# A change to a kernel

A Trainium2 kernel in Tile. Each change is traced through the code before it is run; then its result is given, and at the end why.

## The inputs

From the reference program:

~~~python
kernel_name = 'mk_sandwich_d2_jaxref_r8_4a3301'
~~~

The reference program's inputs, by name, type and shape:

~~~text
L0_attn_x: float32 [2, 1024, 128]
L0_attn_Wq: float32 [512, 128]
L0_attn_Wk: float32 [512, 128]
L0_attn_Wv: float32 [1024, 128]
L0_ffn_gate_w: float32 [8, 128]
L0_ffn_w1: float32 [8, 128, 128]
L0_ffn_b1: float32 [8, 128]
L0_ffn_w2: float32 [8, 128, 128]
L0_ffn_b2: float32 [8, 128]
L0_ffn_w3: float32 [8, 128, 128]
L0_ffn_b3: float32 [8, 128]
L0_ffn_sw1: float32 [256, 128]
L0_ffn_sw2: float32 [256, 128]
L0_ffn_sw3: float32 [128, 256]
L1_attn_Wq: float32 [128, 128]
L1_attn_bq: float32 [128]
L1_attn_Wk: float32 [128, 128]
L1_attn_bk: float32 [128]
L1_attn_Wv: float32 [128, 128]
L1_attn_bv: float32 [128]
L1_attn_Wo: float32 [128, 128]
L1_attn_bo: float32 [128]
L1_ffn_wqkv: float32 [2, 128, 1536]
L1_ffn_q_scale: float32 [2, 64]
L1_ffn_k_scale: float32 [2, 64]
L1_ffn_wo: float32 [2, 512, 128]
L1_ffn_ln_g: float32 [2, 128]
L1_ffn_ln_b: float32 [2, 128]
L1_ffn_w1: float32 [2, 128, 682]
L1_ffn_b1: float32 [2, 682]
L1_ffn_w2: float32 [2, 341, 128]
L1_ffn_b2: float32 [2, 128]
~~~

## The kernel

This version passes the check below. Parts that the changes do not touch are left out, as marked.

~~~python
from contextlib import ExitStack
from itertools import chain
import numpy as np
import concourse.bass as bass
import concourse.tile as tile
from concourse import mybir
from concourse._compat import with_exitstack
F32 = mybir.dt.float32
F32R = mybir.dt.float32r
F16 = mybir.dt.float16
BF16 = mybir.dt.bfloat16
I32 = mybir.dt.int32
# ... lines 13 to 15 left out
PSUM = bass.MemoryType.PSUM
ENGINES = [getattr(mybir.EngineType, n) for n in ("PE", "DVE", "Activation", "Pool")]
B, N, D = 2, 1024, 128
NT = N // 128
# ... lines 20 to 23 left out
class Core:
    def __init__(self, tc, A):
        self.tc, self.nc, self.A = tc, tc.nc, A
        self.last = {}
    def pool(self, name, bufs, side, **kw):
        return self.tc.tile_pool(name=name, bufs=bufs, side=side, reuse_waits="tile", **kw)
    def psum(self, name, bufs):
        return self.tc.tile_pool(name=name, bufs=bufs, space=PSUM, reuse_waits="tile")
    def f(self, ap):
        return ap.bitcast(F32)
    def mm3(self, out, lh, ll, rh, rl, start=True, stop=True, **kw):
        mm = self.nc.tensor.matmul
        mm(out, lh, rh, start=start, stop=False, **kw)
        mm(out, lh, rl, start=False, stop=False, **kw)
        mm(out, ll, rh, start=False, stop=stop, **kw)
# ... lines 39 to 46 left out
        for _ in range(3):
# ... lines 48 to 51 left out
    def exp_tables(self, after=None):
# ... lines 53 to 56 left out
    def ln_stats(self, pool, src, T=NT, newton=False):
        nc = self.nc
        st = pool.tile([128, T, 6], F32, name="ln_st")
        mv = pool.tile([128, T, 2], F32, name="ln_mv")
        for t in range(T):
            nc.vector.bn_stats(st[:, t, :], src(t))
            nc.vector.bn_aggr(mv[:, t, :], st[:, t, :])
        rs = pool.tile([128, T], F32, name="ln_rs")
        nc.vector.tensor_scalar(rs, mv[:, :, 1], EPS, None, ALU.add)
        if newton:
            return mv, self.rsqrt(pool, rs, T, EPS)
        rstd = pool.tile([128, T], F32, name="ln_rstd")
        nc.gpsimd.tensor_tensor(rstd, rs, self.nhalf[:, :T], ALU.pow)
        return mv, rstd
# ... lines 71 to 77 left out
    def ln_tokens(self, pool, src, name):
        mv, rstd = self.ln_stats(pool, lambda t: src[:, t, :])
        xn = pool.tile([128, NT, D], F32, name=name)
# ... lines 81 to 83 left out
    def ln_to(self, pool, dst, src, mv, rstd, scalar=False):
        if scalar:
            T = len(dst)
            nb = pool.tile([128, T], F32, name="ln_nb")
            self.nc.vector.scalar_tensor_tensor(nb, mv[:, :T, 0], -1.0, rstd[:, :T], ALU.mult, ALU.mult)
        for t, y in enumerate(dst):
            if scalar:
                self.nc.scalar.activation(y, src(t), AF.Identity, scale=rstd[:, t : t + 1], bias=nb[:, t : t + 1])
            else:
                self.ln_apply(y, src(t), mv, rstd, t)
# ... lines 94 to 98 left out
    def queue(self, f, *args):
        traced = self.nc.cur_bb.bb.instructions
        start = len(traced)
        r = self.behind(f, *args)
        for i in traced[start:]:
            if i.engine in ENGINES:
                self.last[i.engine] = i
        return r
    def add_ln_steps(self, pool, X, src, T, t0):
        mv, rstd = self.ln_stats(pool, src, T)
        yield
        y = pool.tile([128, T, D], F32, name="ln_y")
        self.ln_to(pool, [y[:, t, :] for t in range(T)], src, mv, rstd, True)
        yield
        self.nc.vector.tensor_tensor(X[:, t0 : t0 + T, :], X[:, t0 : t0 + T, :], y, ALU.add)
    def add_ln(self, pool, X, src, T=NT, t0=0, y=None, scalar=False):
        nc = self.nc
        mv, rstd = self.ln_stats(pool, src, T)
        if y is None:
            y = pool.tile([128, T, D], F32, name="ln_y")
        self.ln_to(pool, [y[:, t, :] for t in range(T)], src, mv, rstd, scalar)
        nc.vector.tensor_tensor(X[:, t0 : t0 + T, :], X[:, t0 : t0 + T, :], y, ALU.add)
    def split_r(self, hi, lo, src):
        a = self.nc.scalar.copy(hi, src)
        return a, self.nc.vector.tensor_tensor(lo, src, self.f(hi) if hi.dtype == F32R else hi, ALU.subtract)
    def transposed(self, ps_pool, xn, c):
        ps = ps_pool.tile([128, 512], F32, name="sm")
        for i in range(4):
            self.nc.tensor.transpose(ps[:, 128 * i : 128 * i + 128], xn[:, 4 * c + i, :], self.ident)
        return ps
    def split_T(self, pool, ps_pool, xn, name):
        h = pool.tile([128, N], F32R, name=name + "h")
        l = pool.tile([128, N], F32R, name=name + "l")
        for c in range(2):
            ps = self.transposed(ps_pool, xn, c)
            s = slice(512 * c, 512 * c + 512)
            self.split_r(h[:, s], l[:, s], ps)
        return h, l
def phase1(k, X):
    nc, A = k.nc, k.A
    H, R = 8, 64
    QSCALE = 16.0
    MSCALE = 64.0
    with ExitStack() as es:
        pool = lambda name, bufs: es.enter_context(k.pool(name, bufs, "left"))
        wp = pool("p1w", 1)
        xp = pool("p1x", 1)
# ... lines 146 to 151 left out
        ps_sm = k.ps_sm
        big = lambda: ps_big.tile([128, 2, 512], F32, name="big")
        flat = lambda ps: ps.rearrange("p a n -> p (a n)")
        w = tp.tile([128, 2, 512], F32, name="w")
        nc.sync.dma_start(w, A["t_wqk"])
        wqh = tp.tile([128, 2, 512], F16, name="wqh")
        wql = tp.tile([128, 2, 512], F16, name="wql")
        wv = tp.tile([128, H, D], F32, name="wv")
        wvh = wp.tile([128, H, D], F16, name="wvh")
        wvl = wp.tile([128, H, D], F16, name="wvl")
        V = [[wp.tile([128, NT, 2, D + 1], F16, name=f"V{i}{n}") for n in "hl"] for i in range(2)]
        mz = [wp.tile([128, 4, 128], F16, name=f"mz{i}") for i in range(2)]
        ones = wp.tile([128, 128], F16, name="ones")
        def scaled(hi, lo, src, scale):
            a = nc.scalar.activation(hi, src, AF.Copy, scale=scale)
            return a, nc.vector.scalar_tensor_tensor(lo, src, scale, hi, ALU.mult, ALU.subtract)
        S = {}
        def tokens(b):
            xn = tp.tile([128, NT, D], F32, name="xn")
            xTh, xTl = x2.tile([128, N], F16, name="xTh"), x2.tile([128, N], F16, name="xTl")
            for c in range(2):
                src = X[:, NT * b + 4 * c : NT * b + 4 * c + 4, :]
                mv, rstd = k.ln_stats(x2, lambda t: src[:, t, :], 4, False)
                yield
                k.ln_to(x2, [xn[:, 4 * c + t, :] for t in range(4)], lambda t: src[:, t, :], mv, rstd, scalar=b == 1)
                s = slice(512 * c, 512 * c + 512)
                yield
                hi, _ = k.split_r(xTh[:, s], xTl[:, s], k.transposed(ps_sm, xn, c))
                S["first"] = S.get("first", hi)
            S["x", b] = xTh, xTl
        def project(pair, which):
            b, a = pair // 4, pair % 4
            xTh, xTl = S["x", b]
            ps = big()
            ws = slice(128 * a, 128 * a + 128)
            for c in range(2):
                s = slice(512 * c, 512 * c + 512)
                k.mm3(ps[:, c, :], wqh[:, which, ws], wql[:, which, ws], xTh[:, s], xTl[:, s])
            n = "qk"[which]
            hi, lo = qp.tile([128, N], F16, name=n + "h"), qp.tile([128, N], F16, name=n + "l")
            S[n, pair] = hi, lo
            scaled(hi, lo, flat(ps), QSCALE / VSCALE)
        def values_of(pair, c):
            b, a = pair // 4, pair % 4
            xTh, xTl = S["x", b]
            vh, vl = V[pair % 2]
            ps = big().rearrange("p a (t n) -> p (a t) n", t=2)
            hs = slice(2 * a, 2 * a + 2)
            for i in range(4):
                ts = slice(512 * c + 128 * i, 512 * c + 128 * i + 128)
                k.mm3(ps[:, i, :], xTh[:, ts], xTl[:, ts], wvh[:, hs, :], wvl[:, hs, :])
            src = ps.rearrange("p t (e d) -> p t e d", e=2)
            s = slice(4 * c, 4 * c + 4)
            k.split_r(vh[:, s, :, :D], vl[:, s, :, :D], src)
        rows = (slice(0, 64), slice(64, 128))
        def maxima(n):
# ... lines 208 to 210 left out
            ps = big()
            for e, r in enumerate(rows):
# ... lines 213 to 215 left out
            S["red"] = nc.vector.tensor_reduce(S["n", u][:, i // 2, c, :], ps, AX.X, ALU.max, negate=True)
            if i == 7:
                negated(u)
        def negated(u):
            nm = S.pop(("n", u))
            nb = up.tile([128, 4, 2], F32, name="nb")
            nc.vector.tensor_tensor(nb, nm[:, :, 0, :], nm[:, :, 1, :], ALU.min)
            nc.vector.tensor_scalar(mz[u % 2][:, :, 0:128:64], nb, 1.0 / MSCALE, None, ALU.mult)
        def as_rows(u):
            z = mz[u % 2]
            ps = flat(big())[:, :512]
            for i in range(4):
                nc.tensor.matmul(ps[:, 128 * i : 128 * i + 128], z[:, i, :], k.ident16, start=True, stop=True)
            S["m", u] = up.tile([128, 512], F16, name="mrow")
            nc.scalar.copy(S["m", u], ps)
        def scores(n):
            u, j = n // 8, n % 8
            pair, c = u // 2, u % 2
            (qh, ql), (kh, kl), m = S["q", pair], S["k", pair], S["m", u]
            ks, qs = slice(128 * j, 128 * j + 128), slice(512 * c, 512 * c + 512)
            st = big()
            for i, (l, r) in enumerate(((kh, qh), (kh, ql), (kl, qh), (ones, m))):
                for e, d in enumerate(rows):
                    nc.tensor.matmul(
                        st[:, e, :], l[d, :] if i == 3 else l[d, ks], r[d, :] if i == 3 else r[d, qs], start=i == 0, stop=i == 3
                    )
            p = pp.tile([128, 2, 512], F32, name="p", bufs=3)
            S["exp"] = nc.scalar.activation(p, st, AF.Exp, scale=QSCALE**-2)
            hl = pp.tile([128, 2, 2, 512], F16, name="hl", bufs=18)
            nc.scalar.copy(hl[:, 0], p)
            S["lo"] = nc.gpsimd.tensor_tensor(hl[:, 1], p, hl[:, 0], ALU.subtract)
            S["p", n] = hl
        def values(n):
            u, i = n // 8, n % 8
            pair, c, e = u // 2, u % 2, i % 2
            t = 4 * c + i // 2
            vh, vl = V[pair % 2]
            S["u", n] = po = ps_u.tile([128, D + 1], F32, name="pu") if n % 2 else ps_sm.tile([128, D + 1], F32, name="sm")
            ts = slice(128 * (t % 4), 128 * (t % 4) + 128)
            for j in range(NT):
                hl = S["p", 8 * u + j]
                k.mm3(po, hl[:, 0, e, ts], hl[:, 1, e, ts], vh[:, j, e, :], vl[:, j, e, :], start=j == 0, stop=j == NT - 1)
        def accumulate(n):
            u, i = n // 8, n % 8
            pair, c, e = u // 2, u % 2, i % 2
            b, h, t = pair // 4, 2 * (pair % 4) + e, 4 * c + i // 2
            po = S.pop(("u", n))
            ri = up.tile([128, 1], F32, name="ri")
            nc.vector.reciprocal(ri, po[:, D : D + 1])
            acc = k.acc
            if h == 0:
                nc.vector.tensor_scalar(acc[:, t, :], po[:, :D], ri, None, ALU.mult)
            else:
                nc.vector.scalar_tensor_tensor(acc[:, t, :], po[:, :D], ri, acc[:, t, :], ALU.mult, ALU.add)
            if h == H - 1 and i == 7:
                args = X, lambda t: acc[:, 4 * c + t, :], 4, NT * b + 4 * c
# ... lines 272 to 278 stand in the diff
            nc.gpsimd.memset(mz[i], 0.0)
            nc.gpsimd.memset(V[i][0][:, :, :, D : D + 1], VSCALE)
            nc.gpsimd.memset(V[i][1][:, :, :, D : D + 1], 0.0)
        for _ in tokens(0):
            pass
        scaled(wqh, wql, w, VSCALE)
        with k.tc.issue_after(S["first"].ins):
            nc.scalar.dma_start(wv, A["t_wv"])
            k.rest(nc.scalar)
        yield "main"
        ps_big = es.enter_context(k.psum("p1b", 3))
        ps_u = es.enter_context(k.psum("p1u", 1))
        for i in range(2):
            project(0, i)
        done = 0
        ahead = 12
        lag = 9
        for m in range(steps + lag + 1):
            if m == 0:
                while done < 8:
                    k.queue(maxima, done)
                    done += 1
                k.queue(as_rows, 0)
                k.behind(scaled, wvh, wvl, wv, VSCALE)
            if m < steps:
                k.queue(scores, m)
            if m == 100:
                projecting.close()
            while done < min(steps, m + 1 + ahead):
                k.queue(maxima, done)
                done += 1
            if 0 <= m - lag - 1 < steps:
                k.queue(accumulate, m - lag - 1)
            if "finish" in S and m % 2:
                k.queue(next, S["finish"], None)
            if 0 <= m - lag < steps:
                k.queue(values, m - lag)
            if m % 8 == 4 and m + 4 < steps:
                k.queue(as_rows, m // 8 + 1)
            if m % 16 in (1, 3) and m // 16 + 1 < B * H // 2:
                k.queue(project, m // 16 + 1, m % 16 // 2)
            if m == 22:
                more = tokens(1)
            if m in (22, 26, 30, 36, 42):
                k.queue(next, more, None)
            if m in (2, 4):
# ... lines 325 to 338 stand in the diff
        gp = pool("p2g", 1)
        dp = es.enter_context(k.tc.tile_pool(name="p2d", bufs=2, space=bass.MemoryType.DRAM))
# ... lines 341 to 378 stand in the diff
            ps = ps_sm.tile([128, NT, E], F32, name="sm")
            for t in range(NT):
                nc.tensor.matmul(ps[:, t, :], xT[:, 128 * t : 128 * t + 128], gwT, start=True, stop=True)
            m = gp.tile([128, NT], F32, name="m")
            nc.vector.tensor_reduce(m, ps, AX.X, ALU.max)
# ... lines 384 to 389 stand in the diff
            nc.vector.tensor_reduce(m, ex, AX.X, ALU.add)
            ri = gp.tile([128, NT], F32, name="ri")
# ... lines 392 to 552 stand in the diff
    with ExitStack() as es:
        pool = lambda name, bufs: es.enter_context(k.pool(name, bufs, "left"))
        cp = pool("p3c", 1)
        xp = pool("p3x", 1)
        ps_sm = k.ps_sm
        work = lambda: xp.tile([128, NT, D], F32, name="work")
        causal = cp.tile([128, 2, 128], BF16, name="causal")
        nc.gpsimd.dma_start(causal, A["c_causal"])
        identb = cp.tile([128, 128], BF16, name="identb")
        nc.vector.tensor_copy(identb, k.ident)
        pick = cp.tile([128, 4], F32, name="pick")
        nc.sync.dma_start(pick, A["c_pick3"])
        bias = cp.tile([96, 2, G], F32, name="bias")
        nc.sync.dma_start(bias, A["t_bqk3"])
        scale = HD**-0.5
        nc.vector.tensor_scalar(bias[:, 0, :], bias[:, 0, :], scale, None, ALU.mult)
        bvo = cp.tile([128, 2, D], F32, name="bvo")
        for i, n in enumerate(("bv", "bo")):
            nc.sync.dma_start(bvo[:, i, :], A["L1_attn_" + n].partition_broadcast(128))
        wqk = {}
        for i, n in enumerate("qk"):
            w = work().rearrange("p t d -> p (t d)")[:, : G * 96].rearrange("p (g m) -> p g m", g=G)
            nc.sync.dma_start(w, A["t_wqk3"][:, i])
            h = cp.tile([128, G, 96], F32R, name=n + "wh")
            l = cp.tile([128, G, 96], F32R, name=n + "wl")
            if n == "q":
                nc.vector.tensor_scalar(w, w, scale, None, ALU.mult)
            k.split_r(h, l, w)
            wqk[n] = h, l
            yield
        wvo = {}
        for n in "vo":
            w = work()[:, 0, :]
            nc.sync.dma_start(w, A["L1_attn_W" + n])
            h = cp.tile([128, D], F32R, name=f"w{n}h")
            l = cp.tile([128, D], F32R, name=f"w{n}l")
            k.split_r(h, l, w)
            wvo[n] = h, l
            yield
        S = {}
        def tokens(b):
            Xb = X[:, NT * b : NT * b + NT, :]
            mv, rstd = k.ln_stats(xp, lambda t: Xb[:, t, :])
            yield
            xn = work()
            xTh = xp.tile([128, N], F32R, name="xTh")
            xTl = xp.tile([128, N], F32R, name="xTl")
            S["x", b] = xTh, xTl
            for c in range(2):
                for t in range(4 * c, 4 * c + 4):
                    k.ln_apply(xn[:, t, :], Xb[:, t, :], mv, rstd, t)
                yield
                ps = k.transposed(ps_sm, xn, c)
                s = slice(512 * c, 512 * c + 512)
                k.split_r(xTh[:, s], xTl[:, s], ps)
                yield
        yield from tokens(0)
        yield "main"
        wp = pool("p3w", 1)
# ... lines 612 to 619 left out
        def bank():
            turn[0] += 1
            other = turn[0] * 3 % 6 < 3 and not turn[1]
            return pz.tile([128, 512], F32, name="bankz") if other else pb.tile([128, 512], F32, name="bank")
        of = (vp, wp)
        V = [of[i].tile([128, NT, 16, HD + 1], F32, name=f"V{i}") for i in range(2)]
        V16 = [of[i].tile([128, NT, 16, 32], F16, name=f"W{i}") for i in range(2)]
        mx = wp.tile([128, G, NT, 32], F16, name="mx")
        nc.sync.dma_start(mx, A["c_mx3"])
        mx2 = wp.tile([128, 2, 4, 4], F16, name="mx2")
        ao = [k.acc, wp.tile([128, NT, D], F32, name="ao")]
# ... lines 631 to 634 left out
        def values_of(b):
            xTh, xTl = S["x", b]
            for c in range(2):
                ps = ps_sm.tile([128, 4, D], F32, name="sm")
                for i in range(4):
                    ts = slice(512 * c + 128 * i, 512 * c + 128 * i + 128)
                    k.mm3(ps[:, i, :], xTh[:, ts], xTl[:, ts], *wvo["v"])
                for i in range(4):
                    hd = lambda ap: ap.rearrange("p (h d) -> p h d", d=HD)
                    nc.vector.tensor_tensor(V[b][:, 4 * c + i, :, 0:HD], hd(ps[:, i, :]), hd(bvo[:, 0, :]), ALU.add)
                v, h = V[b][:, 4 * c : 4 * c + 4, :, 0:HD], V16[b][:, 4 * c : 4 * c + 4]
                nc.scalar.copy(h[:, :, :, 0:HD], v)
                nc.gpsimd.tensor_tensor(h[:, :, :, HD + 1 : 2 * HD + 1], v, h[:, :, :, 0:HD], ALU.subtract)
                yield
        def make(u, n):
            b, g = u // G, u % G
            xTh, xTl = S["x", b]
            wh, wl = wqk[n]
            i = 0 if n == "q" else 1
            stk = qp.tile([128, N], F16, name=n + "st", bufs=3 if n == "q" else 1)
            S["dma"] = nc.sync.dma_start(stk[96:128, :], A["c_rows3"][i, g])
            bc = bias[:, i, g : g + 1]
            lo = slice(32, 64) if n == "q" else slice(64, 96)
            for c in range(2):
                s = slice(512 * c, 512 * c + 512)
                ps = bank()
                k.mm3(ps[:96, :], wh[:, g, :], wl[:, g, :], xTh[:, s], xTl[:, s])
                nc.scalar.activation(stk[:96, s], ps[:96, :], AF.Identity, bias=bc)
                nc.vector.scalar_tensor_tensor(stk[lo, s], ps[lo, :], bc[lo, :], stk[lo, s], ALU.add, ALU.subtract)
            if n == "k":
                kz = qp.tile([128, 4, N], F16, name="kz")
                for a in range(4):
                    if u and a < 2:
                        S["kz"] = nc.gpsimd.tensor_scalar(kz[:, a, :], stk, pick[:, a : a + 1], None, ALU.mult)
                    else:
                        nc.vector.tensor_scalar(kz[:, a, :], stk, pick[:, a : a + 1], None, ALU.mult)
                stk = kz
            S[n, u] = stk
        units = []
        for t in range(NT):
            for e in range(t // 4 + 1):
                m = {1: 4, 2: 2}.get(t + 1 - 4 * e, 1)
                units += [(t, e, a, m) for a in range(0, 4, m)]
        def max_pass(u, i):
            t, e, a0, m = units[i]
# ... lines 680 to 704 left out
        def scores(n):
# ... lines 706 to 720 left out
            hl = None
            if n % 2 == 0:
                hl = pp.tile([128, 2, 4, 512], F16, name="hl", bufs=2)
# ... lines 724 to 726 left out
        def values(n):
# ... lines 728 to 733 left out
            pt, hl, s, w = S.pop(("p", n))
            parts = [(V[b], lambda a: pt[:, a, :w])]
            if hl is not None:
                parts = [(V16[b], lambda a, i=i: hl[:, i, a, :w]) for i in (1, 0)]
# ... lines 738 to 757 left out
            ps = ps_sm.tile([128, 4, 4, 32], F32, name="sm")
# ... lines 759 to 770 left out
        def finish(b, c):
            oh = op.tile([128, 512], F32R, name="oh", bufs=1)
            ol = op.tile([128, 512], F32R, name="ol", bufs=1)
            k.split_r(oh, ol, k.transposed(ps_sm, ao[b], c))
            ps = ps_sm.tile([128, 4, D], F32, name="sm")
            for i in range(4):
                ts = slice(128 * i, 128 * i + 128)
                k.mm3(ps[:, i, :], oh[:, ts], ol[:, ts], *wvo["o"])
            y = op.tile([128, 4, D], F32, name="y")
            nc.vector.tensor_tensor(y, ps, bvo[:, 1, :].unsqueeze(1).to_broadcast([128, 4, D]), ALU.add)
            k.add_ln(op, X, lambda t: y[:, t, :], 4, NT * b + 4 * c, y=y)
# ... lines 782 to 785 left out
        ahead = 12
        for n in "qk":
            make(0, n)
        done = 0
        later = chain(tokens(1), values_of(1))
# ... lines 791 to 814 left out
def phase4(k, X):
    nc, A = k.nc, k.A
    H, HD, HID = 8, 64, 341
    with ExitStack() as es:
        pool = lambda name, bufs: es.enter_context(k.pool(name, bufs, "right"))
        cp = pool("p4c", 1)
        ps_sm = k.ps_sm
# ... lines 822 to 832 left out
        F = [X[:, NT * b : NT * b + NT, :] for b in range(B)]
        def normalize(b):
            nc.sync.dma_start(kept[:, NT * b : NT * b + NT, :], F[b])
            mv, rstd = k.ln_stats(cp, lambda t: F[b][:, t, :])
# ... lines 837 to 842 left out
        def weights(l, own, work):
            def split(pool, name, shape, dt, src, **kw):
                w = work(shape)
                nc.sync.dma_start(w, src)
                if dt == F16:
                    nc.gpsimd.tensor_scalar(w, w, OSCALE, None, ALU.mult)
                h, lo = pool.tile(shape, dt, name=name + "h"), pool.tile(shape, dt, name=name + "l")
                nc.scalar.copy(h, w)
                nc.gpsimd.tensor_tensor(lo, w, k.f(h) if dt == F32R else h, ALU.subtract)
                return h, lo
# ... lines 853 to 865 left out
            w1 = split(own, "w1", [128, 6, D], F32R, A["t_f1"][l])
            yield
            w2 = split(own, "w2", [128, 3, D], F32R, A["t_f2"][l])
# ... lines 869 to 871 left out
        S = {}
# ... lines 873 to 901 left out
        for _ in normalize(1):
# ... lines 903 to 905 left out
        wp = pool("p4w", 1)
        sp = pool("p4s", 2)
        ps = [es.enter_context(k.psum(f"p4{n}", b)) for n, b in zip("xyz", (3, 3, 1))]
# ... lines 909 to 911 left out
            return ps[turn[0] // 3].tile([128, 512], F32, name="b1")
# ... lines 913 to 919 left out
        from_sm = lambda shape, dt: ps_sm.tile(shape, dt, name="sm")
# ... lines 921 to 928 left out
        K = [wp.tile([128, H, 192], F16, name=f"K{i}") for i in range(RK)]
        V = [wp.tile([128, H, HD + 1], F32, name=f"V{i}") for i in range(RV)]
# ... lines 931 to 956 left out
        def stage_a(i):
            l, b, t = where(i)
            wqh, wql, tab = W[l][0], W[l][1], W[l][9]
            hTh, hTl = S["h", l, b, t // 4]
            ts = slice(128 * (t % 4), 128 * (t % 4) + 128)
            rot = ep.tile([128, 2, H, HD], F32, name="rot")
            t2 = ep.tile([128, 2, H, HD], F32, name="t2")
            sq = sq_place
            for j in range(2):
                pj = bank("a")
                js = slice(512 * j, 512 * j + 512)
                k.mm3(pj, hTh[:, ts], hTl[:, ts], wqh[:, js], wql[:, js])
                pv = heads(pj)
                nc.scalar.activation(sq[:, j], pv, AF.Square)
                bc = lambda ap, m: ap.unsqueeze(1).to_broadcast([128, H, m])
                nc.vector.tensor_tensor(rot[:, j], pv, bc(tab[:, 2 * j, t, :], HD), ALU.mult)
                halves = lambda ap: ap.rearrange("p h (e d) -> p h e d", e=2)
                sin = tab[:, 2 * j + 1, t, :].rearrange("p (e d) -> p e d", e=2).unsqueeze(1).to_broadcast([128, H, 2, 32])
                nc.vector.tensor_tensor(halves(t2[:, j]), halves(pv)[:, :, ::-1, :], sin, ALU.mult)
            S["a", i] = rot, t2, sq
# ... lines 977 to 1024 left out
        def stage_b2(i):
# ... lines 1026 to 1028 left out
            ts = slice(128 * (t % 4), 128 * (t % 4) + 128)
# ... lines 1030 to 1041 left out
        def stage_c(i):
            l, b, t = where(i)
            k0 = i % RK
            Q, Qz = S["q", i]
            mk = mask0 if t == 0 else mask
            for g in range(2):
                pg = bank("c").rearrange("p (h n) -> p h n", h=4)
                nc.tensor.matmul(pg, identb, bc4(mk[:, 0, :]), start=True, stop=False)
                for h in range(4 * g, 4 * g + 4):
                    for w in range(2):
                        nc.tensor.matmul(
                            pg[64 * w : 64 * w + 64, h % 4, :],
                            Qz[:, h, 64 * w : 64 * w + 64],
                            K[k0][:, h, 64 * w : 64 * w + 128],
                            start=False,
                            stop=h % 4 == 3,
                            tile_position=(0, 64 * w),
                        )
                nc.vector.tensor_reduce(mz[i % 2][:, 4 * g : 4 * g + 4], pg, AX.X, ALU.max, negate=True)
            S["z", i] = mz[i % 2]
            if t < NT - 1:
                dst = Kc[b] if t == 3 else K[(i + 1) % RK][:, :, 0:64]
                if ENG["kc"] == "a":
                    keep(nc.scalar.activation(dst, K[k0][:, :, 128:192], AF.Copy, scale=fac[:, t : t + 1]))
                else:
                    keep(nc.vector.tensor_scalar(dst, K[k0][:, :, 128:192], fac[:, t : t + 1], None, ALU.mult))
# ... lines 1068 to 1073 left out
        def stage_d(i):
# ... lines 1075 to 1079 left out
            for g in range(2):
                st = bank("d").rearrange("p (h w n) -> p h w n", h=4, w=2)
                nc.tensor.matmul(st, identb, bc4(mk[:, 1, :]), start=True, stop=False)
                for j in range(4):
                    h = 4 * g + j
                    nc.tensor.matmul(st[:, j, :, :], pick[:, h, :], mT, start=False, stop=False)
                    for w in range(2):
                        kw = K[k0][:, h, 64 * w : 64 * w + 128]
# ... lines 1088 to 1129 left out
        def stage_g(l, b, t0, T, last):
# ... lines 1131 to 1135 left out
            def place(name, other):
# ... lines 1137 to 1139 left out
                return sp.tile([128, 512], F32, name=name, bufs=1)
# ... lines 1141 to 1146 left out
            mv, rstd = k.ln_stats(sp, lambda t: hc[:, t, :], T)
# ... lines 1148 to 1185 left out
            yT = place("hc", "sq")[:, :n]
# ... lines 1187 to 1192 left out
            if l == 1:
# ... lines 1194 to 1196 left out
                mv, rstd = k.ln_stats(sp, lambda t: F[b][:, t0 + t, :], T)
# ... lines 1198 to 1215 left out
        while i < 32 + late[-1] or gens:
            if i == 2:
                own = es.enter_context(k.pool("p4v", 1, "right"))
            if i == 12:
                gens.append(weights(1, own, lambda shape: ep.tile(shape, F32, name="t2")))
# ... lines 1221 to 1234 left out
            if 0 <= n < 32:
                l, b, t = where(n)
                if n in ENDS:
                    T = n - ([-1] + ENDS)[ENDS.index(n)]
# ... lines 1239 to 1241 left out
def tile_kernel(ctx: ExitStack, tc: tile.TileContext, A, out, first=1, last=4):
    nc = tc.nc
    k = Core(tc, A)
    const = ctx.enter_context(tc.tile_pool(name="const", bufs=1))
    X = const.tile([128, B * NT, D], F32, name="X")
    tokens = lambda t: A["L0_attn_x"].rearrange("b (t p) d -> p (b t) d", p=128)[:, t, :]
# ... lines 1248 to 1250 left out
    k.ident = const.tile([128, 128], F32, name="ident")
# ... lines 1252 to 1260 left out
    k.tri = const.tile([128, 8, 8], F32, name="tri")
    k.bsel = const.tile([128, 8], F32, name="bsel")
    k.acc = const.tile([128, NT, D], F32, name="acc")
    k.ps_sm = ctx.enter_context(tc.tile_pool(name="ps_sm", bufs=1, space=PSUM))
# ... lines 1265 to 1274 left out
    k.later = []
# ... lines 1276 to 1280 left out
    for i, g in enumerate(gens):
        while not ready[i]:
            prepare(i)
        def tick(*after):
            with ExitStack() as es:
                for ins in after:
                    es.enter_context(tc.issue_after(ins.ins))
                prepare(i + 1)
        k.tick = tick
        for _ in g:
# ... lines 1291 to 1297 left out
def consts():
# ... lines 1299 to 1301 left out
    bsel = np.zeros((128, 8), np.float32)
# ... lines 1303 to 1306 left out
    tri = np.tril(np.ones((8, 8), np.float32), -1)
# ... lines 1308 to 1310 left out
    rows = np.zeros((2, 4, 4, 8, N), np.float16)
# ... lines 1312 to 1370 left out
    w1 = a["L1_ffn_w1"].reshape(2, 128, 2, 341)
# ... lines 1372 to 1394 left out
~~~

## The check

Each version is built for the chip and then run in the instruction-level simulator with its race detector on. The run must end, and the outputs must be finite and agree with the reference within bounds. A version can fail by a data race, a semaphore race, a deadlock, NaN or inf, wrong values, a read of memory that it has not written, or a refusal by the build. The simulator fills memory that was never written with NaN and refuses most reads of bytes that still belong to an earlier tile. Tile gives a tile its slot at its first write; tiles of one tag take their slots in the order in which the code first writes them, while other ready work may be reordered; a deadlock over slots is found when the kernel is built.

## Change 1, to the kernel above

~~~diff
--- before.py
+++ after.py
@@ -272,7 +272,7 @@
                 if b == 0 or c == 0:
                     S["finish"] = k.add_ln_steps(xp, *args)
                 else:
-                    k.later.append(lambda pool: k.add_ln(pool, *args, scalar=True))
+                    k.later.append(lambda pool: k.add_ln_steps(pool, *args))
         steps = B * H // 2 * 16
         nc.gpsimd.memset(ones, MSCALE)
         for i in range(2):
@@ -325,14 +325,12 @@
                 k.queue(values_of, 0, m // 2 - 1)
             if m % 16 in (13, 15) and m // 16 + 1 < B * H // 2:
                 k.queue(values_of, m // 16 + 1, m % 16 // 2 - 6)
-            if m in (72, 76, 80, 84, 88, 92) or m >= 101 and m % 2 == 0:
+            if m in (72, 76, 82, 86, 92) or m >= 101 and m % 2 == 0:
                 k.queue(k.tick)
-def np_halves(w):
-    v = w.rearrange("p t d -> p (t d)")
-    return [v[:, 512 * i : 512 * i + 512].rearrange("p (t d) -> p t d", d=64) for i in range(2)]
 def phase2(k, X):
     nc, A = k.nc, k.A
     E = 8
+    WS = 64.0
     with ExitStack() as es:
         pool = lambda name, bufs: es.enter_context(k.pool(name, bufs, "right"))
         sp = pool("p2s", 1)
@@ -341,38 +339,42 @@
         ps_sm = k.ps_sm
         big = lambda: ps_big.tile([128, 2, 512], F32, name="big")
         flat = lambda ps: ps.rearrange("p a n -> p (a n)")
-        work = lambda: gp.tile([128, NT, 128], F32, name="work")
+        work = lambda **kw: gp.tile([128, NT, 128], F32, name="work", **kw)
         gb = sp.tile([128, 4 * E], F32, name="gb")
         nc.sync.dma_start(gb, A["t_gb"])
         gwT = gb[:, 0:E]
         b1 = lambda e: gb[:, E + e : E + e + 1]
-        b2 = lambda e: gb[:, 2 * E + e : 2 * E + e + 1]
+        bs = sp.tile([128, 2, E], F32, name="bs")
         W = {}
-        def load(pool, n, m, raw, split=nc.vector):
-            w = raw[:, :m, :]
+        def load(n, m):
+            w = work(bufs=2)[:, :m, :]
             nc.sync.dma_start(w, A["t_" + n])
-            yield
-            h, l = pool.tile([128, m, D], F32R, name=n + "h"), pool.tile([128, m, D], F32R, name=n + "l")
-            nc.scalar.copy(h, w)
-            split.tensor_tensor(l, w, k.f(h), ALU.subtract)
+            return n, m, w
+        def parts(n, m, w):
+            h, l = sp.tile([128, m, D], F16, name=n + "h"), sp.tile([128, m, D], F16, name=n + "l")
+            nc.scalar.activation(h, w, AF.Copy, scale=WS)
+            nc.vector.scalar_tensor_tensor(l, w, WS, h, ALU.mult, ALU.subtract)
             W[n] = h, l
         S = {}
         def tokens(b, xp):
             Xb = X[:, NT * b : NT * b + NT, :]
-            mv, rstd = k.ln_stats(gp, lambda t: Xb[:, t, :])
-            yield
-            xn = work()
-            xT = xp.tile([128, N], F32, name="xT")
-            xTh = xp.tile([128, N], F32R, name="xTh")
-            xTl = xp.tile([128, N], F32R, name="xTl")
-            S[b] = xT, xTh, xTl
-            k.ln_to(gp, [xn[:, t, :] for t in range(NT)], lambda t: Xb[:, t, :], mv, rstd, scalar=True)
-            yield
+            xn = work(bufs=2)
+            xT = gp.tile([128, N], F32, name="xT")
+            xTh, xTl = xp.tile([128, N], F16, name="xTh"), xp.tile([128, N], F16, name="xTl")
+            S[b] = [xT, xTh, xTl]
+            ln = []
+            for c in range(2):
+                ln.append(k.ln_stats(gp, lambda t: Xb[:, 4 * c + t, :], 4))
+                yield
+            for c in range(2):
+                ts = range(4 * c, 4 * c + 4)
+                k.ln_to(gp, [xn[:, t, :] for t in ts], lambda t: Xb[:, 4 * c + t, :], *ln[c], scalar=True)
+                yield
             for c in range(2):
                 s = slice(512 * c, 512 * c + 512)
                 ps = k.transposed(ps_sm, xn, c)
+                k.split_r(xTh[:, s], xTl[:, s], ps)
                 nc.scalar.copy(xT[:, s], ps)
-                k.split_r(xTh[:, s], xTl[:, s], xT[:, s])
                 yield
         def gates(b, xp):
             xT = S[b][0]
@@ -384,6 +386,7 @@
             bc = lambda ap: ap.unsqueeze(2).to_broadcast([128, NT, E])
             lg = gp.tile([128, NT, E], F32, name="lg")
             nc.vector.tensor_tensor(lg, ps, bc(m), ALU.subtract)
+            yield
             ex = gp.tile([128, NT, E], F32, name="ex")
             nc.scalar.activation(ex, lg, AF.Exp)
             yield
@@ -392,161 +395,201 @@
             nc.vector.reciprocal(ri, m)
             sc = gp.tile([128, NT, E], F32, name="sc")
             nc.vector.tensor_tensor(sc, ex, bc(ri), ALU.mult)
-            cmp, c2 = (work_.rearrange("p t (i e) -> p t i e", e=E) for work_ in np_halves(work()))
+            yield
+            cmp, c2 = (gp.tile([128, NT, E, E], F32, name=n) for n in ("cmp", "c2"))
             mine = sc.unsqueeze(3).to_broadcast([128, NT, E, E])
             other = sc.unsqueeze(2).to_broadcast([128, NT, E, E])
+            nc.vector.tensor_tensor(c2, other, mine, ALU.is_equal)
+            nc.gpsimd.tensor_tensor(c2, c2, k.tri.unsqueeze(1).to_broadcast([128, NT, E, E]), ALU.mult)
             nc.vector.tensor_tensor(cmp, other, mine, ALU.is_gt)
-            nc.vector.tensor_tensor(c2, other, mine, ALU.is_equal)
-            yield
-            nc.vector.tensor_tensor(c2, c2, k.tri.unsqueeze(1).to_broadcast([128, NT, E, E]), ALU.mult)
-            nc.vector.tensor_tensor(cmp, cmp, c2, ALU.add)
+            yield
+            nc.gpsimd.tensor_tensor(cmp, cmp, c2, ALU.add)
+            yield
             rank = gp.tile([128, NT, E], F32, name="rank")
             nc.vector.tensor_reduce(rank, cmp, AX.X, ALU.add)
-            rows = work()
-            nc.gpsimd.memset(rows, 0.0)
-            for o in (0, 32):
-                nc.vector.tensor_scalar(rows[:, :, o : o + E], rank, 1.5, None, ALU.is_lt)
-            nc.vector.tensor_tensor(rows[:, :, 64 : 64 + E], sc, rows[:, :, 0:E], ALU.mult)
-            yield
-            rT = xp.tile([128, N], F32R, name="rT")
-            sT = gp.tile([128, N], F32, name="sT")
+            rows = gp.tile([128, NT, 64], F32, name="rows")
+            if b == 0:
+                nc.gpsimd.memset(rows, 0.0)
+            nc.vector.tensor_scalar(rows[:, :, 0:E], rank, 1.5, None, ALU.is_gt)
+            nc.vector.tensor_scalar(rank, rank, 1.5, None, ALU.is_lt)
+            nc.vector.tensor_tensor(rows[:, :, 32 : 32 + E], sc, rank, ALU.mult)
+            yield
+            nT = xp.tile([E, N], F32, name="nT")
+            sT = gp.tile([64, N], F32, name="sT")
             for c in range(2):
                 s = slice(512 * c, 512 * c + 512)
-                ps = k.transposed(ps_sm, rows, c)
-                nc.scalar.copy(rT[0:64, s], ps[0:64, :])
-                nc.scalar.copy(sT[64 : 64 + E, s], ps[64 : 64 + E, :])
+                ps = ps_sm.tile([128, 512], F32, name="sm")
+                for i in range(4):
+                    nc.tensor.transpose(ps[0:64, 128 * i : 128 * i + 128], rows[:, 4 * c + i, :], k.ident)
+                nc.scalar.copy(nT[:, s], ps[0:E, :])
+                nc.scalar.copy(sT[32 : 32 + E, s], ps[32 : 32 + E, :])
                 yield
             sd = dp.tile([E, N], F32, name="sd")
-            nc.sync.dma_start(sd, sT[64 : 64 + E, :])
-            S[b] += rT, sd
-        b3n = sp.tile([128, D], F32, name="b3n")
-        b3r = sp.tile([128, D], F32R, name="b3r")
-        b3s = sp.tile([128, E, D], F32R, name="b3s")
-        def biases():
-            nc.gpsimd.memset(b3n, 0.0)
-            nc.sync.dma_start(b3n[0:E, :], A["L0_ffn_b3"])
-            nc.sync.dma_start(b3n[32 : 32 + E, :], A["L0_ffn_b3"])
-            nc.vector.tensor_copy(b3r, b3n)
-            nc.vector.tensor_tensor(b3r[32:64, :], b3n[32:64, :], k.f(b3r[32:64, :]), ALU.subtract)
-            bc = lambda ap, d: ap.unsqueeze(d).to_broadcast([128, E, D])
-            nc.vector.tensor_tensor(b3s, bc(k.f(b3r), 1), bc(k.bsel, 2), ALU.mult)
-        for n in ("sw", "w1", "w3"):
-            yield from load(sp, n, 6 if n == "sw" else E, work(), nc.gpsimd)
-            yield
-        biases()
+            nc.sync.dma_start(sd, sT[32 : 32 + E, :])
+            S[b] += [nT, sd]
+        def constants():
+            z = sp.tile([128, E], F32, name="z")
+            zh, zl = sp.tile([128, E], F16, name="zh"), sp.tile([128, E], F16, name="zl")
+            nc.scalar.activation(z, gb[:, E : 2 * E], AF.Silu)
+            k.split_r(zh, zl, z)
+            yield
+            ps = ps_sm.tile([128, E], F32, name="sm")
+            for e in range(E):
+                k.mm3(ps[:, e : e + 1], *wl("w2", e), zh[:, e : e + 1], zl[:, e : e + 1])
+            cz = sp.tile([128, E], F32, name="cz")
+            nc.vector.tensor_tensor(cz, ps, bs[:, 0, :], ALU.add)
+            nc.vector.scalar_tensor_tensor(cz, cz, -WS, bs[:, 1, :], ALU.mult, ALU.mult)
+            yield
+            ps = ps_sm.tile([E, 128], F32, name="sm")
+            nc.tensor.transpose(ps, cz, k.ident)
+            S["c"] = sp.tile([E, 128], F32, name="cT")
+            nc.scalar.copy(S["c"], ps)
+        w = None
+        for n in ("sw", "w1", "w3", "w2"):
+            later = load(n, 6 if n == "sw" else E)
+            if w:
+                parts(*w)
+            w = later
+            yield
+        parts(*w)
+        nc.vector.tensor_scalar(bs[:, 0, :], gb[:, 2 * E : 3 * E], WS, None, ALU.mult)
+        nc.vector.tensor_scalar(bs[:, 1, :], gb[:, 3 * E : 4 * E], 1 / WS, None, ALU.mult)
+        yield
         x0 = pool("p2x", 1)
-        yield
         yield from tokens(0, x0)
         yield from gates(0, x0)
         yield "main"
         ps_big = es.enter_context(k.psum("p2b", 3))
         xp = pool("p2z", 2)
         vp = pool("p2v", 2)
-        op = pool("p2o", 2)
-        wp = pool("p2w", 1)
         x1 = pool("p2y", 1)
-        def outs(b):
-            S[b] += (xp.tile([128, N], F32, name="yT"),)
         wl = lambda n, i: (W[n][0][:, i, :], W[n][1][:, i, :])
-        def product(ps, w, hi, lo, start=True):
+        def product(ps, w, hi, lo, stop=True):
             for c in range(2):
                 s = slice(512 * c, 512 * c + 512)
-                k.mm3(ps[:, c, :], *w, hi[:, s], lo[:, s], start=start)
+                k.mm3(ps[:, c, :], *w, hi[:, s], lo[:, s], stop=stop)
         def tile_of(name, dt=F32, **kw):
             return vp.tile([128, N], dt, name=name, **kw)
         def fetch(b, e):
-            if e >= 0:
-                sb = tile_of("sb")
+            if e < E:
+                sb = tile_of("sb", bufs=3)
                 S["dma"] = nc.sync.dma_start(sb, S[b][4][e, :].partition_broadcast(128))
                 S["s", b, e] = sb
-        def stage_a(b, e):
-            xT, xTh, xTl = S[b][:3]
-            if e < 0:
-                S["x", b, e] = xTh, xTl
-                return
-            xs = tile_of("xs")
-            nc.vector.tensor_tensor(xs, xT, S.pop(("s", b, e)), ALU.mult)
-            xh, xl = tile_of("xh", F32R, bufs=3), tile_of("xl", F32R, bufs=3)
-            nc.scalar.copy(xh, xs)
-            S["xl"] = nc.gpsimd.tensor_tensor(xl, xs, k.f(xh), ALU.subtract)
-            S["x", b, e] = xh, xl
-        def stage_b(b, e):
-            xh, xl = S.pop(("x", b, e))
-            p1, p3 = big(), big()
-            h = tile_of("h")
-            hh, hl = tile_of("hh", F32R), tile_of("hl", F32R)
-            x3 = tile_of("x3")
-            if e < 0:
-                product(p1, wl("sw", e + 2), xh, xl)
-                S["silu"] = nc.scalar.activation(x3, flat(p1), AF.Silu)
-                product(p3, wl("sw", e + 4), xh, xl)
-                nc.vector.tensor_tensor(h, flat(p3), x3, ALU.mult)
-            else:
-                product(p1, wl("w1", e), xh, xl)
-                S["silu"] = silu = nc.scalar.activation(h, flat(p1), AF.Silu, bias=b1(e))
+        def split(b, e, h, lo):
+            hh, hl = tile_of("hh", F16, bufs=3), tile_of("hl", F16, bufs=3)
+            S["h", b, e] = hh, hl
+            nc.scalar.copy(hh, h)
+            S["split"] = lambda: lo.tensor_tensor(hl, h, hh, ALU.subtract)
+        def first(b, e):
+            p = big()
+            product(p, wl("w1", e) if e < E else wl("sw", e - E), *S[b][1:3])
+            h = tile_of("h", bufs=3)
+            if e < E:
+                nc.vector.tensor_tensor(h, flat(p), S["s", b, e], ALU.mult)
+                silu = nc.scalar.activation(h, h, AF.Silu, bias=b1(e), scale=1 / WS)
                 if (b, e) == units[-1]:
                     k.exp_tables(silu)
-                rT = S[b][3]
+                split(b, e, h, nc.gpsimd)
+            else:
+                nc.scalar.activation(h, flat(p), AF.Silu, scale=1 / WS)
+            S["g", b, e] = h
+        def third(b, e):
+            p = big()
+            product(p, wl("w3", e) if e < E else wl("sw", e - E + 2), *S[b][1:3])
+            if e < E:
+                x3 = tile_of("x3", bufs=3)
+                nc.vector.tensor_tensor(x3, flat(p), S.pop(("s", b, e)), ALU.mult)
+            else:
+                x3 = S["g", b, e]
+                nc.vector.scalar_tensor_tensor(x3, flat(p), 1 / WS, x3, ALU.mult, ALU.mult)
+            S["x3", b, e] = x3
+        def second(b, e):
+            hh, hl = S.pop(("h", b, e))
+            p = big()
+            if e == E:
                 for c in range(2):
-                    nc.tensor.matmul(p3[:, c, :], b3s[0:64, e, :], rT[0:64, 512 * c : 512 * c + 512], start=True, stop=False)
-                product(p3, wl("w3", e), xh, xl, start=False)
-            nc.scalar.copy(hh, h)
-            S["hl"] = nc.vector.tensor_tensor(hl, h, k.f(hh), ALU.subtract)
-            if e >= 0:
-                nc.scalar.copy(x3, flat(p3))
-            S["h", b, e] = hh, hl, x3
-        def stage_c(b, e):
-            hh, hl, x3 = S.pop(("h", b, e))
+                    nc.tensor.matmul(p[:, c, :], S["c"], S[b][3][:, 512 * c : 512 * c + 512], start=True, stop=False)
+            for c in range(2):
+                s = slice(512 * c, 512 * c + 512)
+                k.mm3(p[:, c, :], *(wl("w2", e) if e < E else wl("sw", e - E + 4)), hh[:, s], hl[:, s], start=e != E)
             yT = S[b][5]
-            p2 = big()
-            product(p2, wl("sw", e + 6) if e < 0 else wl("w2", e), hh, hl)
-            if e == -2:
-                nc.scalar.copy(yT, flat(p2))
+            start = (b, e) in (units[0], units[E + 2])
+            if e >= E:
+                if start:
+                    nc.vector.tensor_scalar(yT, flat(p), 1 / WS, None, ALU.mult)
+                else:
+                    nc.vector.scalar_tensor_tensor(yT, flat(p), 1 / WS, yT, ALU.mult, ALU.add)
                 return
-            if e < 0:
-                nc.vector.tensor_tensor(yT, flat(p2), yT, ALU.add)
-                return
-            y = op.tile([128, N], F32, name="y")
-            nc.vector.scalar_tensor_tensor(y, flat(p2), b2(e), x3, ALU.add, ALU.mult)
-            (nc.gpsimd if e % 2 else nc.vector).tensor_tensor(yT, yT, y, ALU.add)
+            y = yT if start else tile_of("y")
+            nc.vector.scalar_tensor_tensor(y, flat(p), bs[:, 0, e : e + 1], S.pop(("x3", b, e)), ALU.add, ALU.mult)
+            if not start:
+                S["add"] = lambda: (nc.vector if e in (4, E - 1) else nc.gpsimd).tensor_tensor(yT, yT, y, ALU.add)
+        def scaled(b, e):
+            x3 = S["x3", b, e]
+            if e < E:
+                nc.scalar.activation(x3, x3, AF.Identity, bias=bs[:, 1, e : e + 1], scale=WS**-2)
+            else:
+                split(b, e, x3, nc.gpsimd)
         def finish(b):
             yT = S[b][5]
             for c in range(2):
-                ps = ps_sm.tile([128, 4, 128], F32, name="sm")
+                ps = ps_sm.tile([128, 4, D], F32, name="sm")
                 for i in range(4):
                     t = 4 * c + i
                     nc.tensor.transpose(ps[:, i, :], yT[:, 128 * t : 128 * t + 128], k.ident)
-                k.add_ln(xp, X, lambda t: ps[:, t, :], 4, NT * b + 4 * c)
-        units = [(b, e) for b in range(B) for e in range(-2, E)]
+                y = xp.tile([128, 4, D], F32, name="yt")
+                nc.scalar.copy(y, ps)
+                yield
+                yield from k.add_ln_steps(xp, X, lambda t: y[:, t, :], 4, NT * b + 4 * c)
+                yield
+        def pending(name):
+            if name in S:
+                S.pop(name)()
+        units = [(0, e) for e in range(E + 2)] + [(1, e) for e in (E, E + 1, *range(E))]
         n = len(units)
-        ahead = chain(tokens(1, x1), gates(1, x1))
-        for i in range(-2, n + 3):
-            if i == -2:
-                for _ in load(wp, "w2", E, work(), nc.gpsimd):
-                    pass
+        def ahead():
+            for f in k.later:
+                yield from f(xp)
+                yield
+            k.later.clear()
+            yield from tokens(1, x1)
+            yield from gates(1, x1)
+        more = ahead()
+        consts = constants()
+        done = iter(())
+        for i in range(-3, n + 3):
+            if 0 <= i < n and i % (E + 2) == 0:
+                S[units[i][0]] += [xp.tile([128, N], F32, name="yT")]
             if 0 <= i < n:
-                if units[i][1] == -2:
-                    outs(units[i][0])
-                stage_b(*units[i])
+                k.queue(first, *units[i])
+            k.queue(pending, "split")
             if 0 <= i - 1 < n:
-                stage_c(*units[i - 1])
-            if i + 2 < n:
-                stage_a(*units[i + 2])
-            if 0 <= i + 4 < n:
-                fetch(*units[i + 4])
-            if i == 2:
-                for f in k.later:
-                    f(xp)
-                k.later.clear()
-            if i >= 2:
-                next(ahead, 0)
-                next(ahead, 0)
+                k.queue(scaled, *units[i - 1])
+                if units[i - 1][1] >= E:
+                    k.queue(pending, "split")
+            k.queue(pending, "add")
+            if i >= 0:
+                k.queue(next, more, None)
+                k.queue(next, done, None)
+            if 1 <= i <= 5:
+                k.queue(next, consts, None)
+            if 0 <= i - 2 < n:
+                k.queue(second, *units[i - 2])
+            if 0 <= i < n:
+                k.queue(third, *units[i])
+            if 0 <= i + 3 < n:
+                k.queue(fetch, *units[i + 3])
+            if i >= 0:
+                k.queue(next, more, None)
+                k.queue(next, done, None)
             for b in range(B):
-                if i - 2 == units.index((b, E - 1)):
-                    finish(b)
+                if i - 2 == (E + 2) * (b + 1) - 1:
+                    done = finish(b)
             if i >= 13:
-                k.tick(S["silu"], S["dma"], S["xl"], S["hl"])
-                k.tick(S["silu"], S["dma"], S["xl"], S["hl"])
+                k.queue(k.tick)
+                k.queue(k.tick)
+        for _ in done:
+            pass
 def phase3(k, X):
     nc, A = k.nc, k.A
     G, HD = 4, 8
~~~

### Trace

1. The diff, in order.
 - Phase 1 tail: `k.later` now holds a generator factory, `add_ln_steps`; phase 1 ticks move to m = 72, 76, 82, 86, 92, then even m ≥ 102.
 - Phase 2 loading: `work(bufs=2)`, fp16 weights scaled by `WS = 64`, new tile `bs`.
 - `tokens`: `xT` moves to `gp`; two `ln_stats` calls of four tiles each are gathered in `ln` before either `ln_to`.
 - `gates`: new tiles `cmp`, `c2`, `rows`, `nT`, `sT` (64 rows), more yields, and `memset(rows)` only for b = 0.
 - `constants`: new tiles `z`, `cz`, `cT`, using the one `sm` bank.
 - Main loop: `first`, `third`, `second`, `scaled`, `finish`, most of them driven by `k.queue`.

2. `k.later`: `args` is `X, lambda, 4, NT * b + 4 * c`, which matches `add_ln_steps(pool, X, src, T, t0)`. Only b = 1, c = 1 appends, and `ahead` drains it with `yield from f(xp)` before `tokens(1)`.

3. Does phase 2 read X of batch 0 too early? The last batch 0 accumulate is n = 63 at m = 73, and its `finish` steps fall at m = 73, 75 and 77. The five early ticks take sw, w1, w3, w2 and the final `parts` with `bs`. The sixth, at m = 102, makes the first `ln_stats`. The order is sound, and even m is also when `values` uses `ps_u`, so the `sm` bank is not held across a tick.

4. Weight staging. `load` of w1 takes the second `work` slot while sw is unread, then `parts(sw)` is traced before w3 is loaded. Two slots suffice.

5. `tokens`, by hand. `gp = pool("p2g", 1)` has one slot per tag, `work` apart. Names act as tags here: the single-bank `ps_sm` pool serves every `name="sm"` tile. `ln_stats` makes `ln_st`, `ln_mv`, `ln_rs` and `ln_rstd`. The new loop is
 `ln.append(k.ln_stats(gp, lambda t: Xb[:, 4 * c + t, :], 4))`, `yield`
 for c = 0 and c = 1, and only afterwards
 `k.ln_to(gp, ..., *ln[c], scalar=True)`.
 So mv(0) and rstd(0) must stay live while mv(1) and rstd(1) are written, with one slot each. The removed code made one `ln_stats` of eight tiles and used it before another.

6. Can the scheduler escape by running `ln_to(0)` before the second statistics? By data alone it could: `ln_to(0)` needs only mv(0), rstd(0) and X, and ready work may pass a stalled write. The steps, though, go through `k.queue`: in phase 1 as `k.queue(k.tick)` and in phase 2 as `k.queue(next, more, None)`. `queue` calls `self.behind(f, *args)` and then sets `self.last[i.engine] = i`. The body of `behind` is left out; its name, the bookkeeping of `last` per engine and the `issue_after` in `tick` show its use, which is to put a block's instructions behind the last one of the previous block on that engine.

7. The cycle, for batch 0 at m = 102, 104, 106.
 - m = 102: `bn_aggr(mv0)`, `rs0`, and on Pool the power into rstd0.
 - m = 104: `bn_aggr(mv1[:, 0, :], ...)` is the first write of mv1 and needs the sole `ln_mv` slot. The block's last VectorE instruction is `tensor_scalar(rs, mv[:, :, 1], EPS, ...)`, which reads mv1.
 - m = 106: `scalar_tensor_tensor(nb, mv[:, :T, 0], ...)` reads mv0 on VectorE. It is queued behind the blocks since m = 104, thus after the tensor_scalar on mv1.
 The slot of mv0 is released only after all its accessors, this nb among them. Hence nb(0) waits for rs(1), rs(1) for mv1, mv1 for the slot, and the slot for nb(0). `newton` is False, so no other VectorE instruction ends the block. Blocks queued between (`maxima`, `accumulate`) only lengthen the chain.
 rstd has the same shape: the power into rstd1 on Pool needs the slot that the ScalarE activations of `ln_to(0)` still read, and those wait for nb(0).

8. Is the cycle avoidable on another schedule? It consists of one data edge, one slot edge and order edges, so reordering cannot break it. For batch 1 the same pair sits at the fourth and fifth `next` of `more`, also queued.

9. `gates`, `rows`: `rows = gp.tile([128, NT, 64], F32, name="rows")` is a fresh tile for each b. For b = 1 only columns 0:8 and 32:40 of each 64 are written, yet `nc.tensor.transpose(ps[0:64, ...], rows[:, 4 * c + i, :], k.ident)` reads all 64. Columns 8:32 and 40:64 still belong to the batch 0 tile. That may be a second fault, an illegal read, met only in simulation.

10. Indices of `S[b]`. `more` needs 3 nexts for `later`, 6 for `tokens`, and 9 for `gates`, the last one running to its end: 18, taken two per i, so finished at i = 8. `fetch` of (1, 0) at i = 9 finds `S[1][4]`, and yT is appended at i = 10 as `S[1][5]`. The count fits.

11. Arithmetic. w2 gives 64·(w2 h); adding `bs[:, 0]` = 64·b2 and multiplying by x3 = (s·w3x + b3)/64 gives the expert output. cz = -64·(w2 silu(b1) + b2)·b3, applied to experts of rank above 1.5 and then divided by 64, cancels the unselected ones. `cT` is written at i = 3 and first read at i = 10.

12. `finish` and later reads. For b = 0 the eight steps take i = 12 to 15; phase 3's ticks from i = 13 reach its `ln_stats` on X with the fifth, after the eighth step in trace order. For b = 1 the last `add` is pending from i = 21 and is issued at i = 22 before `next(done)`.

13. Weighing. The `rows` read may fail in simulation for batch 1. The one-slot `ln_mv` held across queued steps already binds in batch 0 and involves only slots and order edges, so the build meets it first. What tempers this is that the body of `behind` is unseen; without its ordering the `rows` read might be first. The forecast is a deadlock over slots found at build.

Verdict before the run: it deadlocks (chance of passing: 5 in 100).

### Result

The version deadlocked.

~~~text
DeadlockException: Deadlock detected!
Tile ln_mv_5512 (needed by I-5514, InstBNStatsAggregate from kernel.py::63) is waiting for a slot of tag 'ln_mv' (without tag= or offset=, a tile's tag is its name) of pool 'p2g' (bufs=1); all of that tag's slots are held by ln_mv_5406.
Tile pu_5592 (needed by I-5593, InstMatmult from kernel.py::36) is waiting for a slot of tag 'pu' (without tag= or offset=, a tile's tag is its name) of pool 'p1u' (bufs=1); all of that tag's slots are held by pu_5486.
If the tiles on a line above must be live at the same time, raise bufs= for their tag or give some of them another tag.
  line 1434, in kernel: with tile.TileContext(nc, schedule_with_timeline_sim=True) as tc:
~~~

## Trying a fix

Steps 5 to 7 found it: `ln_mv_5512`, first written by I-5514 at line 63, is mv(1); `ln_mv_5406` is mv(0), held in `p2g`, bufs=1. The `pu` line likely follows from that stall. The patch consumes each pair first, and mends step 9's `rows` too.

~~~diff
--- before.py
+++ after.py
@@ -363,11 +363,9 @@
             xTh, xTl = xp.tile([128, N], F16, name="xTh"), xp.tile([128, N], F16, name="xTl")
             S[b] = [xT, xTh, xTl]
-            ln = []
             for c in range(2):
-                ln.append(k.ln_stats(gp, lambda t: Xb[:, 4 * c + t, :], 4))
+                mv, rstd = k.ln_stats(gp, lambda t: Xb[:, 4 * c + t, :], 4)
                 yield
-            for c in range(2):
                 ts = range(4 * c, 4 * c + 4)
-                k.ln_to(gp, [xn[:, t, :] for t in ts], lambda t: Xb[:, 4 * c + t, :], *ln[c], scalar=True)
+                k.ln_to(gp, [xn[:, t, :] for t in ts], lambda t: Xb[:, 4 * c + t, :], mv, rstd, scalar=True)
                 yield
             for c in range(2):
@@ -408,7 +406,8 @@
             rank = gp.tile([128, NT, E], F32, name="rank")
             nc.vector.tensor_reduce(rank, cmp, AX.X, ALU.add)
-            rows = gp.tile([128, NT, 64], F32, name="rows")
             if b == 0:
-                nc.gpsimd.memset(rows, 0.0)
+                S["rows"] = gp.tile([128, NT, 64], F32, name="rows")
+                nc.gpsimd.memset(S["rows"], 0.0)
+            rows = S["rows"]
             nc.vector.tensor_scalar(rows[:, :, 0:E], rank, 1.5, None, ALU.is_gt)
             nc.vector.tensor_scalar(rank, rank, 1.5, None, ALU.is_lt)
~~~

The readers of mv(0) and rstd(0) are now traced before mv(1) and rstd(1), so queue order and slot order agree. `tokens` keeps six steps, so the count of 18 holds, and no pool grows. Batch 1 reuses the zeroed `rows` tile, whose other columns stay zero. The remaining risk is another fault behind the deadlock, such as a slot cycle in the requeued main loop or one that rests on left-out lines. Chance of passing: 77 in 100.

The patched version passed the check.

The run confirms that the patched version passes; it was not run on a chip. The `tokens` hunk cures the fault and gives up collecting both halves' statistics before the first `ln_to`. By the same count, two slots each for `ln_mv` and `ln_rstd` should also do. The `rows` hunk was not tested alone, so the pass does not show whether "mends step 9's `rows` too" had anything to mend. That the queue order closes the cycle rests on the left-out `behind`.

## Why change 1 failed

The rule, that a tag's slots must cover all tiles live at once, comes from the message. It decides the case because the reader that would free the first tile is written after the second tile's writer and queued behind it. Before the change, `tokens` made one eight-tile `ln_stats` and `ln_to` consumed it before the generator called it again, so one slot was enough.

On a chip. The build stops while the instructions are being ordered, so no program exists and nothing reaches a chip.

The trace in hindsight. The forecast was right, and step 7 decided it: nb for c = 0 behind the second half's VectorE work.

Step 7, "rstd has the same shape", is false: the second power waits on the c = 0 activations and these on nb, but nb sits on VectorE and the printed lines lead from it to no later Pool power, so that chain does not close.

Step 9, "an illegal read", is not settled by any run shown: the changed version never reached the simulator, and the patch that passed also changed `rows`. The values would be right, since `gp` gives the tag `rows` one slot and the columns that batch 1 does not write still hold the zeros of the batch 0 `memset`; whether the check refuses that read is open. Step 13's two sentences on the `rows` read are open in the same way.

Recounted and right: m = 102, 104, 106; 18 nexts, done at i = 8.

Step 6 rested on the left-out body of `behind`; the results agree with its reading.

To carry over. When a generator is changed to collect several results of a helper before consuming the first, count how many tiles of each helper tag are live at once against that pool's bufs, and check whether the consumer is queued behind the next producer on the same engine.
